# A change to a kernel

A Trainium2 kernel in raw Bass. Each change is traced through the code before it is run; then its result is given, and at the end why.

## The inputs

The reference program's inputs, by name, type and shape:

~~~text
x: float32 [6250, 512]
src: int32 [106250]
dst: int32 [106250]
L0_gnn_Wq: float32 [512, 512]
L0_gnn_bq: float32 [512]
L0_gnn_Wv: float32 [512, 512]
L0_gnn_bv: float32 [512]
L0_gnn_Wg: float32 [512, 512]
L0_gnn_bg: float32 [512]
L0_gnn_gamma: float32 [512]
L0_gnn_beta: float32 [512]
~~~

## The kernel

This version passes the check below. Parts that the changes do not touch are left out, as marked.

~~~python
from contextlib import ExitStack
import numpy as np
import concourse.bass as bass
from concourse import mybir
F32 = mybir.dt.float32
F32R = mybir.dt.float32r
F16 = mybir.dt.float16
BF16 = mybir.dt.bfloat16
I32 = mybir.dt.int32
U32 = mybir.dt.uint32
U16 = mybir.dt.uint16
ALU = mybir.AluOpType
ACT = mybir.ActivationFunctionType
AX = mybir.AxisListType
P = 128
LEAD = 18
BIG = 4096.0
UP = 1024.0
PAIR = 520
# ... lines 20 to 25 left out
def done(n):
    return n + (1 + LEAD)
def freed(n, depth):
    return n + (1 + LEAD - depth)
def build_layer(nc, x, src, dst, Wq, bq, Wv, bv, Wg, bg, gamma, beta, out):
    N, D = x.shape
    E = src.shape[0]
    B = D // P
    TILES = -(-N // P)
# ... lines 35 to 38 left out
    GROUP, STAIRS = 9, 4
# ... lines 40 to 43 left out
    RING = 9
    HOT = 6
    PAIRS = 4
# ... lines 47 to 52 left out
    FUSED = 12
    QV_TILES = TILES - FUSED
# ... lines 55 to 72 left out
    with ctx:
        def sb(name, shape, dt):
            return ctx.enter_context(nc.sbuf_tensor(name, shape, dt))
# ... lines 76 to 82 left out
        pairs = sb("pairs", [P, PAIRS, PAIR], F32)
        with nc.sbuf_tensor("operands_f16", [P, 8, 2 * D], F16) as operands_f16:
            pass
        operands = sb("operands", [P, 8, D], F32R)
        stage = sb("stage", [P, 6, D], F32)
        combine = sb("combine", [P, D], F32)
        bias = sb("bias", [P, 2, D], F32)
        extra_row = sb("extra_row", [P, PAIR], F32)
# ... lines 91 to 99 left out
        squares_out = sb("squares_out", [P, D], BF16)[:, :]
# ... lines 101 to 106 left out
        ident_h = sb("ident_h", [P, P], F16)
        row_v_square = sb("row_v_square", [P, TILES], F32)
        cos_sin_v = sb("cos_sin_v", [P, 2 * TILES], F32)
        dinv = sb("dinv", [P, TILES], F32)
        cos_sin = sb("cos_sin", [P, 2 * TILES], F32)
        row_sum = sb("row_sum", [P, TILES], F32)
        schedule = sb("schedule", [1, 3 * TILES], I32)
# ... lines 114 to 120 stand in the diff
        first_node = sb("first_node", [P, TILES], F32)
        ones = sb("ones", [1, P], F32)
        banks = [bank(f"bank{n}") for n in range(8)]
        gcn_banks = banks[0:2]
        edge_banks = banks[6], banks[7], banks[0], banks[6]
        sum_rows = stage[0:4, 2, :]
# ... lines 127 to 136 left out
        bias_raw = nodes[:, 12 * D:13 * D]
        neg = nodes[:, 40 * D:40 * D + COLS]
        degrees = nodes[:, 42 * D:42 * D + P]
        late = 44 * D
        dst_f = nodes[:, late:late + COLS]
        dst_mod = nodes[:, late + COLS:late + 2 * COLS]
        misc = nodes[:, late + 2 * COLS:late + 2 * COLS + 600]
        undo = nodes[:, late + 2 * COLS + 600:late + 2 * COLS + 600 + P]
# ... lines 145 to 168 left out
        def halves(row):
            return row[:, 0:D // 2].bitcast(F16), row[:, D // 2:D].bitcast(F16)
# ... lines 171 to 174 left out
        def squares_until(t):
            if t < HIST_TILES:
                return min(t + 1, EARLY_SQUARES)
            return min(t + 1, EARLY_SQUARES + 3 * (t - HIST_TILES + 1))
# ... lines 179 to 184 left out
        def tile_of(ap, t, w=D):
# ... lines 186 to 195 left out
        def column(ap, c):
            return ap[:, c:c + 1] if isinstance(c, int) else ap[:, bass.ds(c, 1)]
        s = {}
        for name in (
            "setup_done", "pads_set", "dst_loaded", "src_loaded", "bias_loaded", "g_x_turned",
            "pair_hi", "pair_split", "factors_ready", "squared", "dst_placed", "own_added", "own_linked", "own_loaded", "combined_stored",
            "combine_loaded", "m_split", "v_kept", "q_biased", "rows_bias_loaded",
            "moment_split", "o_turned", "consts_set", "columns_ready", "undo_ready", "stairs_ready", "bias_summed", "degrees_flat", "degrees_turned", "chunk_indexed", "extra_indexed", "extra_staged",
# ... lines 204 to 210 stand in the diff
            "ranges_turned", "schedule_ready", "dst_staged", "bins_used", "bins_ready", "g_x_split",
            "degrees_summed", "dinv_ready", "chunk_hot",
            "extra_ready", "gcn_summed", "v_summed", "spread_step", "extremes_turned",
            "factor_spread", "cs_split", "o_split", "o_normed", "o_root1", "o_stats2",
            "o_root2", "variance_linked", "factors_linked", "norm_linked", "mix_linked",
# ... lines 216 to 223 left out
        pair_stored = [sem(f"pair_stored{n}") for n in range(PAIRS)]
# ... lines 225 to 233 left out
        def surplus_of(eng, seq):
            return eng.value_load(column(schedule, seq + 2 * TILES), min_val=0, max_val=CHUNKS - 1)
        def surplus_range(eng, seq):
            return (eng.value_load(column(schedule, seq), min_val=0, max_val=CHUNKS - 1),
                    eng.value_load(column(schedule, seq + TILES), min_val=PER_TILE, max_val=CHUNKS - 1 + PER_TILE))
        def chunk_number(seq, k):
            return seq * PER_TILE + k
        def nth(t):
            return (t + FUSED) % TILES
        def q_tile(t):
            return tile_of(nodes, nth(t))
# ... lines 245 to 249 left out
            return SIN_AT + 3 * t
        def out_at(n):
# ... lines 252 to 258 stand in the diff
            return operands_f16[:, g % 4, 0:D], operands_f16[:, g % 4, D:2 * D]
        def m_values(g):
# ... lines 261 to 269 stand in the diff
            return t // QV_RING + (v_slot(t) > 0) * (FUSED // 2) if t < QV_TILES else nth(t) // 2
        def in_flight(begin, tiles, q):
# ... lines 272 to 275 left out
        def _(sp):
# ... lines 277 to 290 left out
            def g_load(t):
# ... lines 292 to 294 left out
                else:
                    sp.wait_ge(s["g_x_turned"], freed(t, 2 if t < WIDE + 2 else 4))
                sp.dma_start(stage[0:r, n, :], dram_rows(x, t, r)).then_inc(g_x_loaded[n], 16)
# ... lines 298 to 306 left out
            sp.dma_start(bias[:, 0, :], row(bq)).then_inc(s["bias_loaded"], 16)
            sp.dma_start(bias[:, 1, :], row(bv)).then_inc(s["bias_loaded"], 16)
# ... lines 309 to 315 left out
            def table_store(t):
                sp.wait_ge(s["pair_split"], t + 1)
                sp.dma_start(dram_rows(table, t, P), pairs[:, t % PAIRS, :]).then_inc(pair_stored[t % PAIRS], 16)
            def x_load(t, j):
                sp.wait_ge(s["q_summed"], done(nth(FULL - QV_RING + j)) if t < QV_RING else freed(nth(t), QV_RING))
                both = plain(operands[:, :, :]).rearrange("p (l n) d -> p l n d", l=2)[:, :, 1 + j, :]
                sp.dma_start(both, xt_view(t)).then_inc(x_loaded[j], 16)
            for t in range(0, TILES):
# ... lines 324 to 329 left out
                if t < QV_TILES:
# ... lines 331 to 333 left out
            for n in range(4):
                sp.wait_ge(xt_stored[n], 16 * len(range(n, QV_TILES, 4)))
# ... lines 336 to 339 left out
            for n in range(PAIRS):
                sp.wait_ge(pair_stored[n], 16 * len(range(n, TILES, PAIRS)))
            def own_load(seq):
                sp.wait_ge(s["own_added"], freed(seq, 1))
# ... lines 344 to 350 stand in the diff
                sp.wait_ge(s["m_split"], freed(g, 4))
                sp.dma_start(m_values(g), dram_rows(values, g % TILES, P)).then_inc(mv_loaded[g % 4], 16)
            def combined_load(n):
                sp.wait_ge(o_stored[n % 4], n // 4 * 16)
                sp.wait_ge(s["combined_stored"], n * 16 + 16)
                sp.dma_start(stage[:, 2 + n % 4, :], dram_rows(combined, n, P)).then_inc(oc_loaded[n % 4], 16)
            def out_x_load(n, r):
                sp.wait_ge(s["o_stats2"], freed(n, 2))
                sp.dma_start(stage[0:r, n % 2, :], dram_rows(x, n, r)).then_inc(ox_loaded[n % 2], 16)
            for q in range(-HEAD, STEPS):
# ... lines 361 to 363 left out
                if q >= 0 and k == 10:
                    sp.wait_ge(v_stored[v_slot(seq)], 16 * (v_stores_before(seq) + 1))
                    combine_load(seq)
                for t, at in in_flight(qv_at, QV_TILES, q):
                    if at == 4 and t + QV_RING < QV_TILES:
                        x_load(t + QV_RING, t % QV_RING)
                if q == ANGLES:
                    for t in (FULL - 1, FULL, QV_TILES - 3, QV_TILES - 2, QV_TILES - 1):
                        sp.wait_ge(v_stored[v_slot(t)], 16 * (v_stores_before(t) + 1))
                    sp.wait_ge(s["v_kept"], done(TILES - 1))
                    sp.wait_ge(s["q_biased"], done(TILES - 1))
                    sp.dma_start(bias[:, 1, :], row(bg)).then_inc(s["rows_bias_loaded"], 16)
                    sp.dma_start(bias[:, 0, :], row(gamma)).then_inc(s["rows_bias_loaded"], 16)
# ... lines 377 to 384 left out
                if q == OUT_AT:
                    sp.wait_ge(s["moment_split"], 8)
                    sp.dma_start(bias[:, 1, :], row(beta)).then_inc(s["rows_bias_loaded"], 16)
# ... lines 388 to 395 left out
        def _(pool):
# ... lines 397 to 413 left out
            pool.sem_inc(s["chunk_indexed"], LEAD)
            pool.sem_inc(s["extra_indexed"], LEAD)
            pool.sem_inc(s["extra_staged"], LEAD)
# ... lines 417 to 427 left out
            for n in range(PAIRS):
                pool.wait_ge(pair_stored[n], 16 * len(range(n, TILES, PAIRS)))
            extras_done = pool.alloc_register("pool_extras")
            pool.reg_mov(extras_done, 0)
            def lay_out(seq):
                first = pool.value_load(column(schedule, seq), min_val=0, max_val=CHUNKS - 1)
# ... lines 434 to 443 left out
            def gather_tile(seq, surplus):
# ... lines 445 to 447 left out
                for k in range(PER_TILE):
                    if k == LAY_OUT and seq + 1 < TILES:
                        following = lay_out(seq + 1)
                    if chunk_number(seq, k) >= RING:
                        pool.wait_ge(s["chunk_summed"], freed(chunk_number(seq, k), RING))
                    pool.indirect_dma_start(
# ... lines 454 to 461 stand in the diff
                        had = pool.snap(extras_done)
                        wait_apart(pool, s["extra_summed"], had + LEAD)
                        pool.tensor_copy(extra_dst[:, :], column(dst_cols, c)).then_inc(s["extra_staged"], 1)
                        wait_apart(pool, s["extra_staged"], had + (1 + LEAD))
                        pool.tensor_scalar(extra_dst[:, :], extra_dst[:, :], float(seq * P), None, ALU.subtract)
                        pool.tensor_copy(extra_index[:, :], column(src_cols, c))\
                            .then_inc(s["extra_indexed"], 1)
                        wait_apart(pool, s["extra_indexed"], had + (1 + LEAD))
                        pool.indirect_dma_start(
                            out=extra_row[:, :], out_offset=None, in_=table,
# ... lines 472 to 476 left out
            for seq in range(0, TILES):
                surplus = gather_tile(seq, surplus)
# ... lines 479 to 486 stand in the diff
            act.dma_start(raws[0], Wg.rearrange("(k p) n -> p k n", p=P)).then_inc(s["g_raw_loaded"], 16)
            round_weight(0, "g_raw_loaded", g_hi)
            def g_step(t, n, r):
# ... lines 490 to 492 left out
                act.wait_ge(s["g_summed"], freed(t, 4))
                if t - 4 < QV_TILES:
                    act.wait_ge(xt_stored[t % 4], t // 4 * 16)
                else:
                    act.wait_ge(s["q_summed"], done(nth(t - 4)))
                act.copy(x_hi, turned).then_inc(s["g_x_hi"], 1)
# ... lines 499 to 509 stand in the diff
                act.wait_ge(s["factors_ready"], factors_for(n))
                act.wait_ge(pair_stored[n % PAIRS], n // PAIRS * 16)
                act.activation(halves(pairs[:, n % PAIRS, :])[0], tile_of(nodes, n), ACT.Copy,
                               scale=column(row_factor, n)).then_inc(s["pair_hi"], 1)
            def stairs(b):
                act.wait_ge(s["bins_used"], freed(b, 2))
                for n in range(STAIRS):
                    last = act.activation(mod_hot[b % 2][:, HOTS + n, :], iota_bf[:, :], ACT.Sign,
                                          bias=column(stair_edge, b * STAIRS + n))
                last.then_inc(s["stairs_ready"], 1)
# ... lines 520 to 531 stand in the diff
                act.activation(q, q, ACT.Relu).then_inc(s["q_rect"], 1)
            def q_root(t):
                st = stats[:, nth(t) % 3, :]
                act.wait_ge(s["q_stats"], done(nth(t)))
                act.activation(st[:, 2:3], st[:, 1:2], ACT.Sqrt, bias=ln_eps).then_inc(s["q_root"], 1)
# ... lines 537 to 551 stand in the diff
                if QV_TILES <= u - 3 < TILES:
                    q_normalise(u - 3)
            g_step(0, 0, P)
            g_step(1, 1, P)
            for t in range(0, TILES):
# ... lines 557 to 576 left out
                if t == 40:
                    act.wait_ge(s["limits_ready"], 1)
                if t == 47:
# ... lines 580 to 586 stand in the diff
            for n in range(pairs_until(TILES - 1), TILES):
                pair_hi(n)
            for u in (TILES, TILES + 1, TILES + 2):
                beside_g(u)
            def store_combined(seq):
                act.wait_ge(s["gcn_combined"], done(seq))
                act.dma_start(dram_rows(combined, seq, P), combine[:, 0:D]).then_inc(s["combined_stored"], 16)
            def m_round(g):
                v_hi, _ = m_parts(g)
                act.wait_ge(s["m_summed"], freed(g, 4))
                act.wait_ge(mv_loaded[g % 4], g // 4 * 16 + 16)
                act.activation(v_hi, m_values(g), ACT.Copy, scale=column(cos_sin_v, g % TILES * 2 + g // TILES))\
                    .then_inc(s["m_hi"], 1)
            def moments_hi(sweep):
                for b in range(B):
                    act.wait_ge(s["moment_ready"], 4 * sweep + b + 1)
                    act.activation(weights[:, 2 * sweep, b, :], stage[:, 2 + b, :], ACT.Copy, scale=moment_down)\
                        .then_inc(s["moment_hi"], 1)
            def o_round(n, slot):
                act.wait_ge(s["o_turned"], done(n))
                act.wait_ge(s["o_products"], freed(n, 2))
                act.copy(operands[:, 2 * slot, :], turned_banks[slot][:, :]).then_inc(s["o_hi"], 1)
            def o_root(n, j, which):
                st = stats[:, j, :]
                act.wait_ge(s[f"o_stats{which}"], done(n))
                act.activation(operands[:, 5 + n % 2, :], stage[:, 2 + j, :], ACT.Square, bias=st[:, 1:2],
                               accum_out=st[:, 2:3]).then_inc(s[f"o_squared{which}"], 1)
                act.wait_ge(s[f"o_squared{which}"], n + 1)
                act.activation(st[:, 2:3], st[:, 2:3], ACT.Sqrt, bias=ln_eps, scale=1.0 / D)\
                    .then_inc(s[f"o_root{which}"], 1)
            def o_last(n, j, r):
                z = stage[0:r, 2 + j, :]
                act.wait_ge(s["o_final"], done(n))
                act.activation(z, z, ACT.Identity, scale=stats[0:r, j, 3:4], bias=stats[0:r, j, 4:5])\
                    .then_inc(s["o_scaled2"], 1)
                act.wait_ge(s["o_scaled2"], done(n))
                act.dma_start(dram_rows(out, n, r), z).then_inc(o_stored[j], 16)
            for q in range(-HEAD, STEPS + DRAIN):
                seq, k = q // PER_TILE, q % PER_TILE
                if 0 < q < STEPS and seq > 0 and k == 6:
                    store_combined(seq - 1)
# ... lines 628 to 640 stand in the diff
                    act.wait_ge(s["cos_sin_ready"], 1)
                    act.activation(cs[:, :, 0:2], cos_sin[:, :].rearrange("p (t c) -> p t c", c=2), ACT.Copy, scale=UP)\
                        .then_inc(s["cs_rounded"], 1)
# ... lines 644 to 667 left out
        def _(dve):
            def linked(name, item, count):
# ... lines 670 to 675 left out
                    else:
                        dve.wait_ge(s[name], item * count + step[0])
# ... lines 678 to 688 stand in the diff
            dve.wait_ge(s["consts_set"], 3)
            dve.tensor_copy(ident_h[:, :], ident[:, :]).then_inc(s["ident_ready"], 1)
# ... lines 691 to 693 left out
            dve.tensor_tensor(g_lo, raws[0], plain(g_hi), ALU.subtract).then_inc(s["raw_split"], 1)
# ... lines 695 to 714 left out
            def factors(a, b):
                square, scale, factor = row_square[:, a:b], row_scale[:, a:b], row_factor[:, a:b]
                dve.wait_ge(s["squared"], b)
# ... lines 718 to 725 left out
            def pair_split(n):
                pair = pairs[:, n % PAIRS, :]
                hi, lo = halves(pair)
                dve.wait_ge(s["pair_hi"], n + 1)
                dve.scalar_tensor_tensor(lo, tile_of(nodes, n), column(row_factor, n), hi, ALU.mult, ALU.subtract)
                dve.tensor_copy(scale_of(pair), column(row_scale, n)).then_inc(s["pair_split"], 1)
            def between_tiles(t):
# ... lines 733 to 737 left out
                if t == 1:
                    dve.wait_ge(s["bias_loaded"], 48)
                    dve.tensor_tensor(bias[:, 1, :], bias[:, 1, :], bias_raw, ALU.add).then_inc(s["bias_summed"], 1)
                if 3 <= t < 3 + 4 * B and t % 2:
                    n, b = 1 + (t - 3) // (2 * B), (t - 3) // 2 % B
                    dve.wait_ge(s["raw_rounded"], n + 1)
                    dve.tensor_tensor(weights[:, 2 * n - 1, b, :], raws[n][:, b, :], plain(weights[:, 2 * n - 2, b, :]),
                                      ALU.subtract).then_inc(s["raw_split"], 1)
# ... lines 746 to 792 left out
                if t == 41:
                    link(dve.tensor_tensor(col[0:TILES, 1:2], col[0:TILES, 1:2], col[0:TILES, 2:3], ALU.max))
                    dve.tensor_tensor(col[0:TILES, 3:4], col[0:TILES, 1:2], col[0:TILES, 2:3], ALU.subtract)                        .then_inc(s["ranges_ready"], 1)
# ... lines 796 to 798 left out
                if t == 45:
                    dve.wait_ge(s["schedule_ready"], 1)
                    dve.sem_inc(s["setup_done"], 1)
            def bins(b):
                c0, half = b * GROUP, b % 2
                dve.wait_ge(s["bins_used"], freed(b, 2))
# ... lines 805 to 807 left out
                for c in range(HOTS):
                    last = dve.tensor_scalar(mod_hot[half][:, c, :], iota_bf[:, :], column(dst_mod, c0 + c), None,
                                             ALU.is_equal)
                last.then_inc(s["bins_ready"], 1)
            def g_split(t, n, r):
# ... lines 813 to 815 left out
                dve.wait_ge(s["g_x_hi"], done(t))
                dve.tensor_tensor(x_lo, turned, plain(x_hi), ALU.subtract).then_inc(s["g_x_split"], 1)
# ... lines 818 to 824 stand in the diff
            def q_bias(t):
                dve.wait_ge(s["q_summed"], done(nth(t)))
                dve.tensor_tensor(q_tile(t), banks[5 + t % QV_RING if t < QV_TILES else 0][:, :], bias[:, 0, :],
                                  ALU.add).then_inc(s["q_biased"], 1)
            def q_variance(t):
                j = nth(t) % 3
                link = linked("variance_linked", nth(t), 1)
                dve.wait_ge(s["q_rect"], done(nth(t)))
                link(dve.bn_stats(bn_parts[:, j, :], q_tile(t)))
                dve.bn_aggr(stats[:, j, 0:2], bn_parts[:, j, :]).then_inc(s["q_stats"], 1)
            def q_factors(t):
                st = stats[:, nth(t) % 3, :]
                link = linked("factors_linked", nth(t), 1)
                dve.wait_ge(s["q_root"], done(nth(t)))
                link(dve.reciprocal(st[:, 3:4], st[:, 2:3]))
                dve.scalar_tensor_tensor(st[:, 4:5], st[:, 0:1], -1.0, st[:, 3:4],
                                         ALU.mult, ALU.mult).then_inc(s["q_scaled"], 1)
            def q_pair(t):
# ... lines 843 to 859 stand in the diff
                if t < HIST_TILES:
                    bins(3 * t)
# ... lines 862 to 872 left out
                if group[2] == TILES:
                    factors(*group[0:2])
# ... lines 875 to 881 stand in the diff
                dve.wait_ge(s["dst_staged"], seq + 1)
                dve.tensor_scalar(dst_in_tile[:, at:at + PER_TILE], dst_slots[:, at:at + PER_TILE], float(seq * P), None,
                                  ALU.subtract).then_inc(s["dst_placed"], 1)
            def chunk(seq, k):
# ... lines 886 to 894 left out
                dve.wait_ge(s["chunk_summed"], freed(n, HOT))
                dve.tensor_scalar(one_hot[:, k % HOT, :], iota_bf[:, :],
                                  column(dst_in_tile, seq % 2 * PER_TILE + k), scale_of(row), ALU.is_equal, ALU.mult)\
                    .then_inc(s["chunk_hot"], 1)
            def add_own(seq):
# ... lines 900 to 902 left out
                hi, lo = halves(own_rows)
                link(dve.scalar_tensor_tensor(combine[:, :], hi, column(own_scale, seq), combine[:, :],
                                              ALU.mult, ALU.add))
                dve.scalar_tensor_tensor(combine[:, :], lo, column(own_scale, seq), combine[:, :],
                                         ALU.mult, ALU.add).then_inc(s["own_added"], 1)
            def extra_chunks(seq, surplus):
                with dve.If(surplus > 0):
                    with dve.Fori(0, surplus):
                        had = dve.snap(extras_done)
                        dve.wait_ge(s["extra_summed"], had + LEAD)
                        dve.wait_ge(s["extra_landed"], had * 16 + 16)
                        dve.tensor_scalar(extra_hot[:, :], iota_bf[:, :], extra_dst[:, 0:1],
                                          scale_of(extra_row), ALU.is_equal, ALU.mult).then_inc(s["extra_ready"], 1)
# ... lines 916 to 924 left out
            def spread_extremes():
                dve.wait_ge(s["q_kept"], done(TILES - 1))
                dve.wait_ge(s["v_squared"], done(TILES - 1))
# ... lines 928 to 946 left out
            def reduce_angles():
# ... lines 948 to 959 left out
                dve.tensor_scalar(pair[:, :, 0], turns, -1.0, HALF_PI, ALU.mult, ALU.add).then_inc(s["angle_ready"], 1)
# ... lines 961 to 966 left out
            def m_split(g):
                v_hi, v_lo = m_parts(g)
                dve.wait_ge(s["m_hi"], done(g))
                dve.scalar_tensor_tensor(v_lo, m_values(g), column(cos_sin_v, g % TILES * 2 + g // TILES), v_hi,
                                         ALU.mult, ALU.subtract).then_inc(s["m_split"], 1)
            def moments(sweep):
                dve.wait_ge(s["m_summed"], done(sweep * TILES + FULL))
# ... lines 974 to 984 left out
                for b in range(B):
                    at = 2 * b + sweep
                    dve.scalar_tensor_tensor(stage[:, 2 + b, :], bias[:, 1, :], moment_sums[:, at:at + 1],
                                             banks[3 + b][:, :], ALU.mult, ALU.add).then_inc(s["moment_ready"], 1)
# ... lines 989 to 993 left out
            def o_split(n, slot):
                dve.wait_ge(s["o_hi"], done(n))
                dve.tensor_tensor(operands[:, 2 * slot + 1, :], turned_banks[slot][:, :],
                                  plain(operands[:, 2 * slot, :]), ALU.subtract).then_inc(s["o_split"], 1)
            def o_norm(n, slot):
                st = stats[:, 4 + slot, :]
# ... lines 1000 to 1007 left out
                dve.tensor_scalar(st[:, 4:6], pair, st[:, 7:8], None, ALU.mult).then_inc(s["o_norm_ready"], 1)
# ... lines 1009 to 1011 left out
            def o_mix(n, j):
                z, slot = stage[:, 2 + j, :], n % 2
                link = linked("mix_linked", n, 2)
                dve.wait_ge(s["o_products"], done(n))
                dve.wait_ge(s["o_norm_ready"], done(n))
# ... lines 1017 to 1026 left out
            def o_affine(n, j):
                z, st = stage[:, 2 + j, :], stats[:, j, :]
                link = linked("affine_linked", n, 4)
                dve.wait_ge(s["o_root1"], done(n))
                link(dve.reciprocal(st[:, 3:4], st[:, 2:3]))
                link(dve.scalar_tensor_tensor(z, z, st[:, 1:2], bias[:, 0, :], ALU.add, ALU.mult))
                link(dve.scalar_tensor_tensor(z, z, st[:, 3:4], bias[:, 1, :], ALU.mult, ALU.add))
                dve.wait_ge(ox_loaded[n % 2], n // 2 * 16 + 16)
                total = dve.scalar_tensor_tensor(z, z, 0.0, stage[:, n % 2, :], ALU.max, ALU.add,
                                                 accum_out=st[:, 0:1])
                less_mean(link, j, total).then_inc(s["o_stats2"], 1)
            def o_factors(n, j):
                st = stats[:, j, :]
                link = linked("o_factors_linked", n, 1)
                dve.wait_ge(s["o_root2"], done(n))
                link(dve.reciprocal(st[:, 3:4], st[:, 2:3]))
                dve.tensor_tensor(st[:, 4:5], st[:, 1:2], st[:, 3:4], ALU.mult)\
                    .then_inc(s["o_final"], 1)
            for q in range(-HEAD, STEPS + DRAIN):
# ... lines 1046 to 1055 left out
                        add_own(seq)
                if q == STEPS:
                    combine_tile(FULL)
# ... lines 1059 to 1064 stand in the diff
                        q_variance(t)
                    if at == late(t, 13):
# ... lines 1067 to 1072 stand in the diff
                    scale_angles()
                if q == ANGLES + 2:
                    reduce_angles()
                if q == ANGLES + 5:
                    split_angles()
                if q == ANGLES + 6:
                    m_split(0)
                    m_split(1)
                for t, at in in_flight(cos_at, TILES, q):
                    if at == 1:
                        m_split(2 + t)
                if q == COS_END:
                    moments(0)
                for t, at in in_flight(sin_at, TILES, q):
                    if at == 1 and t + 2 < TILES:
                        m_split(2 + t + TILES)
                if q == SIN_END:
                    moments(1)
                    o_split(0, 0)
                if q == OUT_AT + 2:
                    dve.wait_ge(s["rows_bias_loaded"], 48)
                for n, at in in_flight(out_at, TILES, q):
                    if at == 5 and n < FULL:
                        o_split(n + 1, (n + 1) % 2)
# ... lines 1097 to 1105 left out
        def _(pe):
            for name in ("g_x_turned", "g_summed", "bins_used", "chunk_summed", "gcn_summed",
                         "v_summed", "q_summed", "m_summed", "o_turned", "o_normed", "o_products"):
                pe.sem_inc(s[name], LEAD)
            pe.sem_inc(s["extra_summed"], LEAD)
# ... lines 1111 to 1156 left out
            def g_turn(t):
                n, r = t % 2, rows_of(t)
                pe.wait_ge(g_x_loaded[x_slot(t)], 16 * x_loads_until(t))
                pe.wait_ge(s["g_x_split"], freed(t, 2))
                turn(banks[1 + n], stage[:, x_slot(t), :], r).then_inc(s["g_x_turned"], 1)
# ... lines 1162 to 1170 left out
            def g_product(t, n, r, blocks):
                pairs = [((operands[:, t % 4, b * P:b * P + r], operands[:, 4 + t % 4, b * P:b * P + r]),
                          (g_hi[:, b, :], g_lo[:, b, :])) for b in blocks]
                return products(banks[3 + n][0:r, :], pairs, blocks[0] == 0, blocks[-1] == B - 1)
            def x_product(bank_, slot, blocks, which):
                pairs = [((operands[:, slot, b * P:(b + 1) * P], operands[:, 4 + slot, b * P:(b + 1) * P]),
                          (weights[:, which, b, :], weights[:, which + 1, b, :])) for b in blocks]
                return products(bank_[:, :], pairs, blocks[0] == 0, blocks[-1] == B - 1)
            def qv_beside_g(t):
                if t == QV_TILES:
                    pe.wait_ge(s["raw_split"], 1 + 2 * B)
                else:
                    pe.wait_ge(s["v_kept"], done(nth(t) - 1))
                x_product(banks[5], t % 4, range(B), 2).then_inc(s["v_summed"], 1)
                if t > QV_TILES:
                    pe.wait_ge(s["q_biased"], done(nth(t) - 1))
                x_product(banks[0], t % 4, range(B), 0).then_inc(s["q_summed"], 1)
            def g_tile(t, n, r):
# ... lines 1189 to 1191 left out
                pe.wait_ge(s["g_kept"], freed(t, 2))
# ... lines 1193 to 1213 left out
            def chunk(seq, k):
                hi, lo = halves(row_ring[k % RING])
                if k == 0:
                    pe.wait_ge(s["gcn_combined"], freed(seq, 2))
# ... lines 1218 to 1222 left out
            def end_tile(seq, surplus):
                with pe.If(surplus > 0):
                    with pe.Fori(0, surplus):
                        had = pe.snap(extras_done)
                        pe.wait_ge(s["extra_ready"], had + 1)
                        hi, lo = halves(extra_row)
# ... lines 1229 to 1235 left out
            def qv_step(t, at):
                j = t % QV_RING
                if at == 0:
# ... lines 1239 to 1243 left out
                    if t >= QV_RING:
                        pe.wait_ge(s["v_kept"], freed(nth(t), QV_RING))
                        pe.wait_ge(s["q_biased"], freed(nth(t), QV_RING))
# ... lines 1247 to 1249 left out
                if at == 2:
                    if t == 0:
                        pe.wait_ge(s["v_kept"], done(FUSED - 1))
# ... lines 1253 to 1267 left out
            def m_products(g, blocks):
                t, sweep = g % TILES, g // TILES
                r = rows_of(t)
# ... lines 1271 to 1283 stand in the diff
            def m_begin(sweep):
                if sweep == 0:
# ... lines 1286 to 1291 stand in the diff
                pe.wait_ge(s["m_split"], done(sweep * TILES))
                if sweep == 0:
# ... lines 1294 to 1298 left out
            def m_step(sweep, t, at):
                g = t + sweep * TILES
                if at == 0:
                    pe.wait_ge(s["m_split"], done(g))
                if at < 3:
                    last = m_products(g, ([0, 1], [2], [3])[at])
                    if at == 2:
                        last.then_inc(s["m_summed"], 1)
# ... lines 1307 to 1312 left out
            def o_turn(n, slot):
                pe.wait_ge(s["o_split"], freed(n, 2))
                pe.wait_ge(s["o_norm_ready"], freed(n, 2))
                for b in range(B):
                    block, cols = turned_banks[slot][:, b * P:(b + 1) * P], slice(b * P, (b + 1) * P)
                    hi, lo = halves(q_tile(n))
                    pe.matmul(block, hi[:, cols], ident_h[:, :], start=True, stop=False)
                    last = pe.matmul(block, lo[:, cols], ident_h[:, :], start=False, stop=True)
                last.then_inc(s["o_turned"], 1)
            def o_pairs(slot, blocks):
                hi, lo = operands[:, 2 * slot, :], operands[:, 2 * slot + 1, :]
# ... lines 1324 to 1330 left out
            def o_product(which, slot, blocks):
                pairs = [(f, (weights[:, 2 * which, b, :], weights[:, 2 * which + 1, b, :]))
                         for b, f in zip(blocks, o_pairs(slot, blocks))]
                return products(banks[3 + 2 * slot + which][:, :], pairs, blocks[0] == 0, blocks[-1] == B - 1)
            def out_step(n, at):
                slot = n % 2
                if at == 0:
                    if n < FULL:
                        o_turn(n + 1, (n + 1) % 2)
                    pe.wait_ge(s["o_split"], done(n))
                    pe.wait_ge(s["o_stats1"], freed(n, 2))
# ... lines 1342 to 1353 left out
                if at == 5:
                    o_product(1, slot, [3]).then_inc(s["o_products"], 1)
            for q in range(-HEAD, STEPS + DRAIN):
# ... lines 1357 to 1379 left out
                if q == 0:
                    pe.wait_ge(s["q_biased"], done(FUSED - 1))
# ... lines 1382 to 1402 left out
~~~

## The check

Each version is built for the chip and then run in the instruction-level simulator with its race detector on. The run must end, and the outputs must be finite and agree with the reference within bounds. A version can fail by a data race, a semaphore race, a deadlock, NaN or inf, wrong values, a read of memory that it has not written, or a refusal by the build. The simulator fills memory that was never written with NaN and refuses most reads of bytes that still belong to an earlier tile. The race detector takes semaphore waits and drains, with what follows from them, as order. Queue order serves between TensorE's matmuls and transposes, except in the row-tile case below; on another engine it does not order a compute instruction's write after an earlier compute instruction's read, whatever the distance. It also counts as data races, when nothing orders them, two engines on one PSUM bank and 32-partition quadrant, reads included; two matmuls from different row tiles of one tiling mode into one bank and quadrant; and two Pool instructions in which different Q7 cores both read or both write the same 16 partitions, the cores being counted from each operand's start partition. A wait on an engine's compute instruction covers its earlier compute instructions. Most reads of SBUF or PSUM bytes last written under another tensor's name are refused, padding included.

## Change 1, to the kernel above

~~~diff
--- before.py
+++ after.py
@@ -114,7 +114,8 @@
         stats = sb("stats", [P, 6, 8], F32)
         moment_sums = sb("moment_sums", [P, 8], F32)
         sums = sb("sums", [P, B, 4], F32R)
-        cs = sb("cs", [P, TILES, 4], F16)
+        cs_wide = sb("cs_wide", [P, 4 * (TILES - 1) + P], F16)
+        cs = cs_wide[:, 0:4 * TILES].rearrange("p (t c) -> p t c", c=4)
         both_parts = sb("both_parts", [4, 2], F32)
         bn_parts = sb("bn_parts", [P, 3, 6], F32)
         small = sb("small", [P, 16], F32)
@@ -204,7 +205,7 @@
             "chunk_summed", "extra_landed", "extra_summed", "raw_rounded",
             "g_summed", "g_x_hi", "g_kept", "degrees_kept", "root_taken",
             "gcn_combined", "q_summed", "q_rect", "q_stats", "q_root", "q_scaled",
-            "q_kept", "q_hi", "q_paired", "v_squared", "angle_ready", "cos_sin_ready", "m_summed", "m_hi", "moment_ready",
+            "q_kept", "q_roomed", "q_hi", "q_paired", "late_roomed", "late_hi", "late_paired", "v_squared", "angle_ready", "cos_sin_ready", "m_summed", "m_hi", "moment_ready",
             "moment_hi", "sums_kept", "sums_turned", "cs_rounded", "o_products", "o_hi", "o_norm_ready", "o_stats1", "o_squared1", "o_squared2",
             "o_final", "o_scaled2", "dve_chain", "edges_f", "ident_ready", "raw_split",
             "edges_turned", "edges_kept", "limits_ready", "limits_turned", "ranges_ready",
@@ -252,7 +253,7 @@
             return OUT_AT + 7 * n
         def out_late(n, at):
             return at if n < FULL else at + max(0, STEPS - 7 - out_at(FULL))
-        LAST_TILE = {4: 4, 7: 3, 9: 4, 10: 5, 12: 6, 13: 7, 15: 9, 17: 11}
+        LAST_TILE = {4: 4, 7: 3, 9: 4, 10: 5, 12: 6, 13: 7, 15: 9, 16: 10, 17: 11}
         def late(t, at):
             return LAST_TILE[at] if t == QV_TILES - 1 else at
         def m_parts(g):
@@ -261,9 +262,11 @@
             return plain(operands[:, 4 + g % 4, :])
         def q_room(t):
             n = nth(t) % 2
-            if t < QV_TILES:
-                return stage[:, n, :]
-            return extra_row[:, 0:D] if n else combine[:, 0:D]
+            return stage[:, n, :] if t < QV_TILES else pairs[:, 1 + n, 0:D]
+        def pair_at(n):
+            return 8 + 12 * n
+        def squares_room(t):
+            return stage[:, 2, :] if t < QV_TILES else combine[:, 0:D]
         def v_slot(t):
             return t % QV_RING if t < QV_TILES else 1 + nth(t) % 2
         def v_stores_before(t):
@@ -344,7 +347,7 @@
                 sp.dma_start(own_rows, dram_rows(table, seq, P)).then_inc(s["own_loaded"], 16)
             def combine_load(seq):
                 if seq == 0:
-                    sp.wait_ge(s["q_paired"], done(FUSED - 1))
+                    sp.wait_ge(s["v_squared"], done(FUSED - 1))
                 sp.wait_ge(s["combined_stored"], seq * 16)
                 sp.dma_start(combine[:, :], dram_rows(values, seq, P)).then_inc(s["combine_loaded"], 16)
             def v_load(g):
@@ -454,8 +457,6 @@
                         out=plain(row_ring[k % RING]), out_offset=None, in_=table,
                         in_offset=bass.IndirectOffsetOnAxis(ap=index_slots[:, at + k:at + k + 1], axis=0)
                     ).then_inc(landed[k % RING], 16)
-                if seq == 0:
-                    pool.wait_ge(s["q_paired"], done(FUSED - 1))
                 with pool.If(surplus > 0):
                     first, end = surplus_range(pool, seq)
                     with pool.Fori(first + PER_TILE, end) as c:
@@ -479,8 +480,9 @@
         @block.scalar
         def _(act):
             for name in ("g_x_hi", "g_kept", "stairs_ready", "q_rect", "q_root",
-                         "q_kept", "q_hi", "v_squared", "m_hi", "o_hi", "o_root1", "o_root2", "o_scaled2"):
+                         "q_kept", "late_hi", "m_hi", "o_hi", "o_root1", "o_root2", "o_scaled2"):
                 act.sem_inc(s[name], LEAD)
+            act.sem_inc(s["q_hi"], LEAD + FUSED)
             def round_weight(n, name, hi):
                 act.wait_ge(s[name], 16)
                 act.copy(hi, raws[n]).then_inc(s["raw_rounded"], 1)
@@ -499,11 +501,9 @@
             def g_keep(t, n, r):
                 act.wait_ge(s["g_summed"], done(t))
                 act.copy(tile_of(nodes, t)[0:r, :], banks[3 + n][0:r, :]).then_inc(s["g_kept"], 1)
-            def square(n, t):
+            def square(n):
                 act.wait_ge(s["g_kept"], done(n))
                 act.wait_ge(s["squared"], n)
-                if t - 1 > QV_TILES:
-                    act.wait_ge(s["v_squared"], done(t - 2 - QV_TILES))
                 act.activation(squares_out, tile_of(nodes, n), ACT.Square, accum_out=column(row_square, n))\
                     .then_inc(s["squared"], 1)
             def pair_hi(n):
@@ -520,12 +520,6 @@
             def v_store(t):
                 act.wait_ge(s["v_kept"], done(nth(t)))
                 act.dma_start(dram_rows(values, t, P), stage[:, 3 + v_slot(t), :]).then_inc(v_stored[v_slot(t)], 16)
-            def v_square(t, squares):
-                act.wait_ge(s["squared"], squares)
-                if nth(t) > 0:
-                    act.wait_ge(s["v_squared"], done(nth(t) - 1))
-                act.activation(squares_out, stage[:, 3 + v_slot(t), :], ACT.Square,
-                               accum_out=column(row_v_square, t)).then_inc(s["v_squared"], 1)
             def q_rectify(t):
                 q = q_tile(t)
                 act.wait_ge(s["q_biased"], done(nth(t)))
@@ -537,15 +531,25 @@
             def q_normalise(t):
                 q, st = q_tile(t), stats[:, nth(t) % 3, :]
                 act.wait_ge(s["q_scaled"], done(nth(t)))
-                act.wait_ge(s["q_paired"], freed(nth(t), 2))
-                act.activation(q_room(t), q, ACT.Relu, scale=st[:, 3:4], bias=st[:, 4:5],
+                if t < QV_TILES:
+                    act.wait_ge(s["q_paired"], freed(nth(t), 2))
+                act.activation(q_room(t) if t < QV_TILES else q, q, ACT.Relu, scale=st[:, 3:4], bias=st[:, 4:5],
                                accum_out=column(row_sum, t)).then_inc(s["q_kept"], 1)
+            def q_first_half(t):
                 act.wait_ge(s["q_kept"], done(nth(t)))
-                act.activation(halves(q)[0], q_room(t), ACT.Copy, scale=UP).then_inc(s["q_hi"], 1)
+                act.activation(halves(q_tile(t))[0], q_room(t), ACT.Copy, scale=UP).then_inc(s["q_hi"], 1)
+            def late_first_half(n):
+                t = QV_TILES + n
+                if n == 0:
+                    for slot in range(PAIRS):
+                        act.wait_ge(pair_stored[slot], 16 * len(range(slot, TILES, PAIRS)))
+                act.wait_ge(s["late_paired"], freed(n, 2))
+                act.copy(q_room(t), q_tile(t)).then_inc(s["late_roomed"], 1)
+                act.wait_ge(s["late_roomed"], n + 1)
+                act.activation(halves(q_tile(t))[0], q_room(t), ACT.Copy, scale=UP).then_inc(s["late_hi"], 1)
             def beside_g(u):
                 if QV_TILES <= u - 1 < TILES:
                     v_store(u - 1)
-                    v_square(u - 1, squares_until(min(u, TILES - 1)))
                     q_rectify(u - 1)
                 if QV_TILES <= u - 2 < TILES:
                     q_root(u - 2)
@@ -580,7 +584,7 @@
                     act.wait_ge(s["ranges_turned"], 1)
                 g_keep(t, t % 2, rows_of(t))
                 for n in range(squares_until(t - 1), squares_until(t)):
-                    square(n, t)
+                    square(n)
                 for n in range(pairs_until(t - 1), pairs_until(t)):
                     pair_hi(n)
                 beside_g(t)
@@ -628,13 +632,17 @@
                 for t, at in in_flight(qv_at, QV_TILES, q):
                     if at == 6:
                         v_store(t)
-                        v_square(t, TILES)
                     if at == late(t, 9):
                         q_rectify(t)
                     if at == late(t, 12):
                         q_root(t)
                     if at == late(t, 15):
                         q_normalise(t)
+                    if at == late(t, 16):
+                        q_first_half(t)
+                for n in range(FUSED):
+                    if q == pair_at(n):
+                        late_first_half(n)
                 if q == ANGLES + 2:
                     act.wait_ge(s["angle_ready"], 1)
                     act.activation(cos_sin[:, :], cos_sin[:, :], ACT.Sin).then_inc(s["cos_sin_ready"], 1)
@@ -678,11 +686,13 @@
                 return link
             link = linked("dve_chain", 0, 0)
             for name in ("g_x_split", "bins_ready", "own_added", "gcn_combined",
-                         "v_kept", "q_biased", "q_stats", "q_scaled", "q_paired", "m_split", "o_split", "o_norm_ready",
+                         "v_kept", "q_biased", "q_stats", "q_scaled", "late_paired", "v_squared", "m_split", "o_split", "o_norm_ready",
                          "o_stats1", "o_stats2", "o_final", "chunk_hot"):
                 dve.sem_inc(s[name], LEAD)
+            dve.sem_inc(s["q_paired"], LEAD + FUSED)
             extras_done = dve.alloc_register("dve_extras")
             dve.reg_mov(extras_done, 0)
+            dve.memset(cs_wide[:, 4 * TILES:], 0.0)
             dve.memset(ln_eps, LN_EPS).then_inc(s["ident_ready"], 1)
             dve.memset(ones[:, :], 1.0).then_inc(s["ident_ready"], 1)
             dve.memset(row_sum[:, :], 0.0)
@@ -818,7 +828,6 @@
             def v_keep(t):
                 slot = v_slot(t)
                 dve.wait_ge(v_stored[slot], v_stores_before(t) * 16)
-                dve.wait_ge(s["v_squared"], freed(nth(t), 2))
                 dve.wait_ge(s["v_summed"], done(nth(t)))
                 dve.tensor_tensor(stage[:, 3 + slot, :], banks[2 + t % QV_RING if t < QV_TILES else 5][:, :], bias[:, 1, :],
                                   ALU.add).then_inc(s["v_kept"], 1)
@@ -843,17 +852,28 @@
                 hi, lo = halves(q_tile(t))
                 dve.wait_ge(s["q_hi"], done(nth(t)))
                 dve.scalar_tensor_tensor(lo, q_room(t), UP, hi, ALU.mult, ALU.subtract).then_inc(s["q_paired"], 1)
+            def late_pair(n):
+                t = QV_TILES + n
+                hi, lo = halves(q_tile(t))
+                dve.wait_ge(s["late_hi"], done(n))
+                dve.scalar_tensor_tensor(lo, q_room(t), UP, hi, ALU.mult, ALU.subtract).then_inc(s["late_paired"], 1)
+            def v_square(t):
+                v = stage[:, 3 + v_slot(t), :]
+                dve.wait_ge(s["v_kept"], done(nth(t)))
+                if nth(t) > 0:
+                    dve.wait_ge(s["v_squared"], done(nth(t) - 1))
+                dve.scalar_tensor_tensor(squares_room(t), v, 1.0, v, ALU.mult, ALU.mult,
+                                         accum_out=column(row_v_square, t)).then_inc(s["v_squared"], 1)
             def keep_beside_g(u):
                 if QV_TILES <= u - 1 < TILES:
                     v_keep(u - 1)
                     q_bias(u - 1)
+                    v_square(u - 1)
             def beside_g(u):
                 if QV_TILES <= u - 2 < TILES:
                     q_variance(u - 2)
                 if QV_TILES <= u - 3 < TILES:
                     q_factors(u - 3)
-                if QV_TILES <= u - 4 < TILES:
-                    q_pair(u - 4)
             g_split(0, 0, P)
             g_split(1, 1, P)
             for t in range(0, TILES):
@@ -875,7 +895,7 @@
             for n in range(pairs_until(TILES - 1), TILES):
                 pair_split(n)
             keep_beside_g(TILES)
-            for u in (TILES, TILES + 1, TILES + 2, TILES + 3):
+            for u in (TILES, TILES + 1, TILES + 2):
                 beside_g(u)
             def place_in_tile(seq):
                 at = seq % 2 * PER_TILE
@@ -1059,6 +1079,8 @@
                 for t, at in in_flight(qv_at, QV_TILES, q):
                     if at == 4:
                         v_keep(t)
+                    if at == 5:
+                        v_square(t)
                     if at == late(t, 7):
                         q_bias(t)
                     if at == late(t, 10):
@@ -1067,6 +1089,9 @@
                         q_factors(t)
                     if at == late(t, 17):
                         q_pair(t)
+                for n in range(FUSED):
+                    if q == pair_at(n) + 3:
+                        late_pair(n)
                 if q == ANGLES:
                     spread_extremes()
                 if q == ANGLES + 1:
@@ -1271,13 +1296,14 @@
                 f_hi, f_lo = halves(q_tile(t))
                 v_hi, v_lo = m_parts(g)
                 f, v = (f_hi[0:r], f_lo[0:r]), (v_hi[0:r], v_lo[0:r])
+                angles = cs_wide[0:r, 4 * t:4 * t + P]
                 for b in blocks:
                     f_b = f[0][:, b * P:(b + 1) * P], f[1][:, b * P:(b + 1) * P]
                     if sweep == 0 and b == 0:
-                        pe.matmul(banks[7][0:4, :], cs[0:r, t, :], f[0], start=False, stop=False,
+                        pe.matmul(banks[7][:, :], angles, f[0], start=False, stop=False,
                                   skip_group_check=True)
                     if sweep == 0 and b == 1:
-                        pe.matmul(banks[7][0:2, :], cs[0:r, t, 0:2], f[1], start=False, stop=False,
+                        pe.matmul(banks[7][:, :], angles, f[1], start=False, stop=False,
                                   skip_group_check=True)
                     last = products(banks[3 + b][:, :], [(f_b, v)], False, False)
                 return last
@@ -1286,6 +1312,7 @@
                     pe.wait_ge(s["v_kept"], done(TILES - 1))
                     pe.wait_ge(s["q_biased"], done(TILES - 1))
                     pe.wait_ge(s["q_paired"], done(TILES - 1))
+                    pe.wait_ge(s["late_paired"], done(FUSED - 1))
                     pe.wait_ge(s["cs_split"], 1)
                 else:
                     pe.wait_ge(s["moment_ready"], 4)
~~~

### Trace

1. The diff, in order.
   - `cs` becomes a view of `cs_wide`, [P, 4*(TILES-1)+P] F16.
   - New semaphores: `q_roomed` (no printed use), `late_roomed`, `late_hi`, `late_paired`.
   - `LAST_TILE` gains 16: 10.
   - `q_room` for late tiles moves from `combine`/`extra_row` to `pairs` slots 1 and 2. `squares_room` is stage slot 2 or `combine`. `pair_at(n)` is 8+12n.
   - SP's combine load waits on `v_squared`; Pool's `q_paired` wait is removed.
   - ACT: LEAD values change, `square` loses a wait, `v_square` goes, normalise is split, and `late_first_half` is added.
   - DVE: LEAD values, a memset of the `cs_wide` tail, a wait removed from `v_keep`, and new `late_pair` and `v_square`.
   - PE: the angle matmuls get 128 stationary columns and write all of bank 7; `m_begin` gains a wait.

2. `cs_wide` bounds. For t = TILES-1, `cs_wide[0:r, 4 * t:4 * t + P]` ends at 4*(TILES-1)+128, exactly the width. For t = 0 it reads columns 0 to 127. The tail from 4*TILES is 124 columns, zeroed by `dve.memset(cs_wide[:, 4 * TILES:], 0.0)`. The front is written through `cs[:, :, 0:2]` on ACT, and its other half by the split in unprinted lines. PE waits `cs_split`, which DVE raises long after the memset; a wait on a compute instruction covers its engine's earlier compute instructions. Every byte is written under the name `cs_wide`. Growth is 248 bytes per partition, and the total cannot be formed.

3. Do the wider matmuls alter rows 0 to 3? Output row j is stationary column 4t+j. Rows 0 and 1 still receive hi·f_hi + hi·f_lo. Rows 2 and 3 receive lo·f_hi as before and now lo·f_lo too, the missing small term of the split product, so it can only refine the sum. Rows 4 to 127 collect other tiles' angles; `sum_rows` has four partitions, so those rows look unused, though the copy itself is left out.
   The Trainium skill says a matmul without the first flag adds where the bit is set and overwrites where it is clear. Rows 4 to 127 hold only finite values when the angle matmuls begin, so neither case makes a NaN.
   Is another engine on quadrants 1 to 3 of bank 7? `q_bias` reads them, and `m_begin` waits `q_biased` for done(TILES-1). Later readers follow `m_summed`. 128 columns by 512 fp32 is one bank, which is legal. Closed by that `q_biased` wait.

4. Semaphore counts. done(n) = n+19. `q_hi` and `q_paired` start at 18+12 = 30; the first ordinary tile has nth 12 and done(12) = 31, its first increment. The last is done(TILES-1) = TILES+18, and 30 + (TILES-12) agrees. `freed(12,2)` = 29 and `freed(13,2)` = 30 pass at once; `freed(14,2)` = 31 needs the first `q_pair`.
   `late_hi` and `late_paired` start at 18 and end at 30 = done(11). `late_roomed` starts at 0 and is waited at n+1. `v_squared` gets its 18 on DVE, no longer on ACT, and all its increments are DVE's, in nth order. No count disagrees.

5. `v_square` on DVE. It reads stage slot 3+v_slot after waiting `v_kept` for done(nth), and waits `v_squared` for done(nth-1) before rewriting its scratch. `scalar_tensor_tensor` with `accum_out` already occurs in `o_affine`, so the form builds. There op1 is add, so that use does not show whether the accumulator always adds; if it followed op1, a product would result. The name `total`, fed to `less_mean`, fits a plain sum, but the Trainium skill does not say which it is. This stays a small risk.

6. `v_keep` lost its `v_squared` wait. Can a DVE write overtake an earlier DVE read of the same slot?
   - Late tiles use slots 1 and 2 by parity: `v_keep` for nth 2 overwrites what `v_square` 0 read. In `keep_beside_g`, `v_square(u - 1)` for nth 1 came before it and waited done(0).
   - At the change-over, t = 1 takes slot 1, last read by nth 10; `v_square` 11 waited for that. t = 2 takes slot 2, last read by nth 11; `v_square` for nth 12 waited for it, two tiles earlier.
   - t = 3 takes slot 0, read by t = 0; `v_square` of t = 1 waited for it.
   Closed by `dve.wait_ge(s["v_squared"], done(nth(t) - 1))`.

7. The scratch rooms. `combine` is written for nth 0 to 11, and the first combine load waits `v_squared` done(11), so the DMA follows all of them. Stage slot 2 may hold x rows in the g phase. PE's reads of them precede the `v_summed` that `v_keep` waits for, and `v_square` follows `v_kept`. `moments` rewrites slot 2 after `spread_extremes` has waited `v_squared` done(TILES-1). No other printed line names slot 2 in between. `extra_row` is no longer scratch, so the Pool wait removed with it has nothing left to guard.

8. ACT `square`. Its dropped wait guarded `squares_out` against ACT's `v_square`, which no longer writes there; `squared` at n still orders successive squares.

9. Ordinary tiles. `q_normalise` writes stage slot nth%2 and `q_first_half` waits `q_kept` done before reading it. q_normalise two tiles later waits `q_paired`, hence the earlier `q_pair`, which waited `q_hi`. For the last tile the steps are 9, 10, 11, in order.

10. Late tiles. `q_normalise` now writes `q` in place; DVE's reads of `q` precede `q_scaled`. `late_first_half` then copies `q_tile` with no printed wait on `q_kept`. Is that an unordered read after a write on ACT?
   - n = 0: ACT waits every `pair_stored` at its final count. The last store follows `pair_split`, which follows `pair_hi(TILES-1)`. That needs tile TILES-1 kept, while `q_normalise` of late tile 0 ran at u = TILES-9. The chain covers it.
   - n = 1: the wait on `late_roomed` at 1 completes an ACT copy issued after all twelve late normalises.
   - n ≥ 2: covered likewise.
   Closed by `act.wait_ge(s["late_roomed"], n + 1)`, with the `pair_stored` loop for n = 0. That wait also separates the copy's read of `q` from the F16 half written over it.

11. Slots 1 and 2 of `pairs`. Table stores have drained by the wait above. Copy n overwrites what `late_pair` n-2 read, and `late_paired` at n+17 is exactly that. Does another user hold these slots? `own_rows` takes a whole table row, and its definition is left out. Printed lines show no other use, so this remains unseen.

12. Deadlock. ACT halves tile n at q = 8+12n and DVE pairs it at q = 11+12n; n = 2 at q = 32 needs DVE's q = 11. The last pair is at q = 143. `ANGLES` is not printed, but it follows nearly all the ordinary tiles' steps, so `m_begin`'s `late_paired` wait should come after. The earlier `pair_stored` wait needs only SP's table stores, which SP issues before its step loop. DVE's shorter tail still reaches `q_factors(TILES-1)` at u = TILES+2.

13. Forecast. No fault follows from the printed lines. The riskiest new access is ACT's copy of `q_tile` in `late_first_half(0)`; the `pair_stored` waits close it through `pair_hi(TILES-1)`. What remains rests on unseen text: the place of `own_rows`, the SBUF total, and the accumulator's operation. The version is expected to pass.

Verdict before the run: it passes the check (chance of passing: 77 in 100).

### Result

The version passed the check. It also gave the right result on a Trainium2 chip.

## Why change 1 passed

A near version failed with a data race:

~~~text
RaceCondition: Single-core race (core 0)
WRITE(pairs) without proper synchronization with prior op READ(pairs) that updates pair_stored3 to 192, but this WRITE only waited on pair_stored3 >= 176. The prior op is SDMA packets on HWDGE queue of SP (qSPDynamicHW) engines 0,1,2,3,4,5,6,7,8,9,10,11,12,13,14,15 (#147 on engine 0).
Prior Instruction I-341 :  SP DMACopy wait:S[pair_split]>=48 out=[dt.float32@scaled_g_set+3128320:[[520, 128], [1, 520]]] in=[dt.float32@pairs_set+1560:[[2080, 128], [1, 520]]] queue=qSPDynamicHW mode=Copy oob_is_err=True cce_op=AluOpType.bypass single_packet=False ant_dge_precooked=True  update:S[pair_stored3]+=16
[cut]
~~~

From that version to this one:

~~~diff
--- before.py
+++ after.py
@@ -267,5 +267,5 @@
             return 8 + 12 * n
         def squares_room(t):
-            return pairs[:, 3, 0:D] if t < QV_TILES else combine[:, 0:D]
+            return stage[:, 2, :] if t < QV_TILES else combine[:, 0:D]
         def v_slot(t):
             return t % QV_RING if t < QV_TILES else 1 + nth(t) % 2
@@ -541,4 +541,7 @@
             def late_first_half(n):
                 t = QV_TILES + n
+                if n == 0:
+                    for slot in range(PAIRS):
+                        act.wait_ge(pair_stored[slot], 16 * len(range(slot, TILES, PAIRS)))
                 act.wait_ge(s["late_paired"], freed(n, 2))
                 act.copy(q_room(t), q_tile(t)).then_inc(s["late_roomed"], 1)
~~~

The easiest place to break was reusing `pairs` as scratch while SP's table stores still read it. The near version put the ordinary tiles' squares in `pairs[:, 3, 0:D]`. Its message names a store reading `pairs_set+1560`, which is 3*520, so slot 3; that store raises `pair_stored3` to 192, while the later write was ordered only after 176. The writer is not named; it is likely DVE's `v_square`, as the late rooms are slots 1 and 2. The 176 fits `pair_hi`'s wait `n // PAIRS * 16` at n = 47, which covers only the slot's previous store.

The passing version moves those squares to `stage[:, 2, :]`. There `v_square` follows `v_kept` and `v_summed`, hence PE's earlier work. For slots 1 and 2, `late_first_half(0)` now waits each `pair_stored[slot]` to its final count before the first copy; `late_paired` at `freed(n, 2)` guards each later reuse. That late copies alone would have raced without the loop is not run.

The deciding rule comes from the message and the Trainium skill: unless a later DMA of its queue is waited for, an SP DMA's read of its source is over for another engine's compute write only once its full semaphore count is waited for, directly or through another engine.

The trace in hindsight. Step 7 decided it: squares kept in stage slot 2. Recounted: 124 tail columns or 248 bytes, `freed(14, 2)` = 31, `late_paired` n+17, last late pair at q = 143. Steps resting on left-out lines: 2 (the split of `cs`), 3 (the copy of bank 7), 7 (uses of slot 2), 11 (`own_rows`) and 12 (`ANGLES`); step 5 left the accumulator's operation open. The pass settles these for the simulator: no clash over `own_rows`, no deadlock, space enough, and an accumulator that gives right values. The chip's right result agrees on the values.

To carry over. When a buffer that DMA stores read is reused as scratch, check that the first new writer is ordered after each slot's final store; a producer's ring wait covers only the slot's previous store.
